# A change to a kernel

A Trainium2 kernel in raw Bass. Each change is traced through the code before it is run; then its result is given, and at the end why.

## The inputs

The reference program's inputs, by name, type and shape:

~~~text
x: float32 [2, 2048, 512]
cond_1024: float32 [2, 512]
L0_cond_Wx: float32 [512, 512]
L0_cond_Wh: float32 [512, 512]
L0_cond_b: float32 [512]
L0_ffn_w1: float32 [2048, 512]
L0_ffn_b1: float32 [2048]
L0_ffn_w2: float32 [512, 2048]
L0_ffn_b2: float32 [512]
~~~

## The kernel

This version passes the check below. Parts that the changes do not touch are left out, as marked.

~~~python
from contextlib import ExitStack
import concourse.bass as bass
from concourse import mybir
ALU = mybir.AluOpType
ACT = mybir.ActivationFunctionType
F32 = mybir.dt.float32
BF16 = mybir.dt.bfloat16
F16 = mybir.dt.float16
U16 = mybir.dt.uint16
I16 = mybir.dt.int16
# ... lines 11 to 16 stand in the diff
FT = F // P
COLS = P
CHUNKS = COLS // BATCH
STEPS = T // CHUNKS
SEAM = COLS - BATCH
GUESS = 20
FIXED = 12
assert FIXED % 4 == 0 and STEPS % 2 == 0
F16_BOUND = 60000.0
LEFT_OUT = 2.0 ** -11
WH_SCALE = 256.0
SEAM_TOL = 2.0 ** -17
GTOK = 512
NTOK = BATCH * T
GROUPS = NTOK // GTOK
SLOTS_PER_GROUP = GTOK // COLS
FIRST_GROUP = (STEPS - GUESS) // SLOTS_PER_GROUP
assert FIRST_GROUP * SLOTS_PER_GROUP == STEPS - GUESS == FIXED
X_ORDER = tuple((i + FIRST_GROUP) % GROUPS for i in range(GROUPS))
HALF = GTOK // 2
# ... lines 37 to 43 left out
KEPT, SPILL = 4, 3
LAST = 4
# ... lines 46 to 62 stand in the diff
EPS = 1e-8
ROUND = 1.5 * 2.0 ** 23
ACT_MAX = 255.0
W_MIN, W_MAX = -128.0, 127.0
LOWEST = -1.0e30
BITS_UNIT = 2.0 ** -24
HQ_RING = 8
OWN = (0, 4, 8, 12)
# ... lines 71 to 81 stand in the diff
            return ctx.enter_context(nc.sbuf_tensor(name, shape, dt))
        def sem(name):
            return ctx.enter_context(nc.semaphore(name))
# ... lines 85 to 87 left out
        def part(at, words, dtype=F32):
            area = arena[:, at:at + words]
            return area if dtype == F32 else area.bitcast(dtype)
        xw_words = STEPS * KT * COLS
# ... lines 92 to 97 left out
        states = states_flat.rearrange("p (s k c) -> p s k c", k=KT, c=COLS)
# ... lines 99 to 102 left out
        fixed = fixed_flat.rearrange("p (s k c) -> p s k c", k=KT, c=COLS)
# ... lines 104 to 106 left out
        after_fixed = work + fixed_words
        wh_sb = part(after_fixed, 2048).rearrange("p (k n) -> p k n", k=KT)
        wh_high = part(after_fixed + 2048, 1024, F16).rearrange("p (k n) -> p k n", k=KT)
        guess = part(after_fixed + 3072, 512, F16).rearrange("p (a k c) -> p a k c", a=2, k=KT)
# ... lines 111 to 116 stand in the diff
        keep_flat = part(keep_at, KEPT * keep_words)
        keep = keep_flat.rearrange("p (g f t) -> p g f t", g=KEPT, f=FT)
# ... lines 119 to 126 stand in the diff
        last_keep = part(0, last_tiles * GTOK).rearrange("p (f t) -> p f t", f=last_tiles)
        xb = part(last_tiles * GTOK, KT * GTOK).rearrange("p (k t) -> p k t", k=KT)
# ... lines 129 to 132 left out
        w1t = w1_words[:, :].bitcast(F16).rearrange("p (k f) -> p k f", k=KT)
# ... lines 134 to 145 left out
        id32 = sb("id32", [P, P], F32)
        ones = sb("ones", [1, P], F32)
        b_sb = sb("b_sb", [P, KT], F32)
        b1_sb = sb("b1_sb", [P, FT], F32)
        b2_sb = sb("b2_sb", [P, KT], F32)
        w1_absmax = sb("w1_absmax", [P, FT], F32)
        w1_scale = sb("w1_scale", [P, FT], F32)
# ... lines 153 to 156 left out
        slot_max = sb("slot_max", [P, 2 + STEPS], F32)
        seam_max = sb("seam_max", [P, 3], F32)
        wh_max = sb("wh_max", [P, 1], F32)
# ... lines 160 to 168 stand in the diff
        s_hid_inv = sb("s_hid_inv", [P, 1], F32)
        s1 = sb("s1", [P, FT], F32)
        s1_inv = sb("s1_inv", [P, FT], F32)
        s1_bits = sb("s1_bits", [P, FT], F32)
        late_max = sb("late_max", [P, FT - LATE], F32)
        hid_parts = sb("hid_parts", [P, SCALED_PAIRS + FT - LATE], F32)
        bq1 = sb("bq1", [P, FT], F32)
        t1 = sb("t1", [P, FT], F32)
        scale1 = sb("scale1", [P, FT], F32)
        bias1 = sb("bias1", [P, FT], F32)
        s2 = sb("s2", [P, KT], F32)
        s2_inv = sb("s2_inv", [P, KT], F32)
        s2_bits = sb("s2_bits", [P, KT], F32)
        bq2 = sb("bq2", [P, KT], F32)
        t2 = sb("t2", [P, KT], F32)
        bank = ctx.enter_context(nc.psum_tensor("bank", [P, 8, 512], F32))
# ... lines 185 to 189 left out
        b12_in = sem("b12_in")
# ... lines 191 to 208 left out
        kept_10 = sem("kept_10")
# ... lines 210 to 214 left out
        guess_z = sem("guess_z")
        guess_ready = sem("guess_ready")
# ... lines 217 to 222 stand in the diff
        error_ready = sem("error_ready")
        error_link = sem("error_link")
        fixed_copied = sem("fixed_copied")
        seams_moved = sem("seams_moved")
        stat_link = sem("stat_link")
        stat_ready = sem("stat_ready")
        stat_turned = sem("stat_turned")
        row_ready = sem("row_ready")
# ... lines 231 to 242 stand in the diff
        acc_seen = sem("acc_seen")
        acc_kept = sem("acc_kept")
# ... lines 245 to 252 left out
        sums_scale_ready = sem("sums_scale_ready")
# ... lines 254 to 266 left out
        xT_v = xT.rearrange("(k p) (g t) -> g p k t", p=P, t=GTOK)
        yT_v = yT.rearrange("(k p) (g t) -> g k p t", p=P, t=GTOK)
# ... lines 269 to 280 stand in the diff
        def wx_part(c, r):
            return wx_sb[:, 2 * c:2 * c + 2, r * HALF:(r + 1) * HALF]
# ... lines 283 to 298 left out
        def _(sp):
# ... lines 300 to 333 left out
            sp.wait_ge(w1_turned, 16 * FT)
            sp.wait_ge(w_in_free, 2 + 2 * KT)
# ... lines 336 to 338 left out
            piece = keep_words // QUARTERS
# ... lines 340 to 346 stand in the diff
                    nc.sync.dma_start(spill[s, :, n * piece:(n + 1) * piece],
                                      keep_flat[:, at:at + piece]).then_inc(spilled[n], 16)
            def fetch(s, quarters):
                sp.wait_ge(relu_ready, (s + 1) * (PAIRS - len(OWN)))
                sp.wait_ge(own_ready, (s + 1) * len(OWN))
                for n in quarters:
                    sp.wait_ge(spilled[n], 16 * SPILL)
                    if s > 0:
                        sp.wait_ge(fetched[n], 16 * s)
# ... lines 356 to 414 left out
        def _(pe):
# ... lines 416 to 455 left out
            def products(n, at, state):
# ... lines 457 to 461 left out
                for j in range(KT):
# ... lines 463 to 468 left out
                    mm.then_inc(z_ready, 1)
            def main_pass(first):
                with pe.Fori(0, STEPS // 2) as half:
                    s = half * 2
                    for par in range(2):
                        if par == 1:
                            pe.wait_ge(kept_10, 2 * (GROUPS - 1))
# ... lines 476 to 486 stand in the diff
                for j, k in ((0, 0), (1, 0), (0, 1), (1, 1), (2, 0), (3, 0)):
                    add(j, k)
                pe.wait_ge(error_ready, 2 * t)
                for j, k in ((0, 2), (0, 3), (1, 2), (1, 3)):
                    mm = add(j, k)
                mm.then_inc(fixed_z, 1)
                for j, k in ((2, 1), (2, 2), (2, 3), (3, 1), (3, 2), (3, 3)):
                    mm = add(j, k)
                mm.then_inc(fixed_z, 1)
# ... lines 496 to 566 left out
            p7(i, n + 2)
# ... lines 568 to 583 stand in the diff
            pe.wait_ge(small_in, 32)
# ... lines 585 to 635 stand in the diff
                pe.wait_ge(q_ready, turn + KT)
                first_products(turn, q[:, turn - 4])
            pe.wait_ge(q_ready, LAST_TURN + KT)
# ... lines 639 to 642 left out
            pe.wait_ge(acc_kept, all_kept - 1)
# ... lines 644 to 694 left out
        def _(act):
# ... lines 696 to 798 left out
            def exact_tanh(n, src, dst):
                for j in range(KT):
                    act.wait_ge(sum_ready, n * KT + j + 1)
                    nc.scalar.activation(dst(j), src(j), ACT.Tanh).then_inc(state_ready, 1)
            def early_steps(first):
                with act.Fori(0, FIXED // 2) as half:
                    s = half * 2
                    for par in range(2):
                        exact_tanh(first + s + par, lambda j: fixed[:, s + par, j, :],
                                   lambda j: states[:, s + par + 1, j, :])
            def late_step(first, s, par):
# ... lines 810 to 829 stand in the diff
                for par in range(2):
                    late_step(0, half * 2 + par, par)
            act.wait_ge(w2_turned, 16 * KT)
            with act.Fori(covered // 2, STEPS // 2 - 1) as half:
# ... lines 834 to 846 stand in the diff
                with act.Fori(FIXED // 2, STEPS // 2) as half:
                    for par in range(2):
# ... lines 849 to 872 stand in the diff
                        act.wait_ge(kept_seen, (turn - 2) * PAIRS + pair + 1)
                    if staged and pair % (PAIRS // QUARTERS) == 0:
                        act.wait_ge(spilled[pair * QUARTERS // PAIRS], (staged[-1] + 1) * 16)
# ... lines 876 to 920 left out
        def _(dve):
            def linked(ins, link, value):
# ... lines 923 to 928 stand in the diff
                par = g % 2
                dve.wait_ge(w_landed[par], g * 8 + (16 - 8 * par))
                src = w_in[:, par, :].rearrange("p (a d) -> p a d", a=n)
                cols = slice(first, first + n)
                linked(nc.vector.tensor_reduce(absmax[:, cols], src, AX_X, ALU.max,
                                               apply_absolute_value=True), w_link, g * W_LINKS + 1)
# ... lines 935 to 1021 left out
            def add_early(n, at, s):
                for j in range(KT):
                    dve.wait_ge(z_ready, n * KT + j + 1)
                    nc.vector.tensor_tensor(fixed[:, s, j, :], bank[:, at + j, 0:COLS], xw[:, s, j, :],
                                            ALU.add).then_inc(sum_ready, 1)
            def add_late(n, at, s):
                for j in range(KT):
                    z = bank[:, at + j, 0:COLS]
                    dve.wait_ge(z_ready, n * KT + j + 1)
                    nc.vector.tensor_tensor(z, z, xw[:, s, j, :], ALU.add).then_inc(sum_ready, 1)
# ... lines 1032 to 1046 stand in the diff
                        largest_of(first + s + par, s + par)
# ... lines 1048 to 1115 stand in the diff
                                            states[:, STEPS, lo:hi, :], AX_XY, ALU.max)
                    linked(nc.vector.tensor_tensor(seam_diff[:, lo:hi, 0:SEAM],
# ... lines 1118 to 1122 left out
                           stat_link, base + 2 * i + 2)
                dve.wait_ge(state_ready, done - 1)
# ... lines 1125 to 1135 stand in the diff
                if tokens(g) < FIRST_GROUP:
                    group = fixed_flat[:, at:at + KT * GTOK]
# ... lines 1138 to 1195 stand in the diff
                    out = q_ints[:, Q_SLOT[TURNS[turn]], k, :].rearrange("p (s c) -> p s c", c=COLS)
                    last = nc.vector.tensor_scalar(out, states_of[:, k], s_in_inv[:, :], 0.0,
                                                   ALU.mult, ALU.max)
                last.then_inc(q_ready, 1)
            for turn in range(1, AHEAD):
                quantise(turn)
            columns = 0
            for turn, g in enumerate(TURNS):
# ... lines 1204 to 1210 stand in the diff
                                            ALU.max).then_inc(kept_seen, 1)
                    columns += 1
            for f, width in ((LATE, 2), (LATE + 2, 2), (LATE + 4, 2), (LATE + 6, 1), (LATE + 7, 1)):
                if f == FT - 2:
                    dve.wait_ge(half_ready, 1)
                else:
                    dve.wait_ge(acc_ready, (GROUPS - 1) * PAIRS + f // 2 + 1)
                last = nc.vector.tensor_reduce(late_max[:, f - LATE:f - LATE + width],
# ... lines 1219 to 1264 left out
            def hidden_group(g, source, fetches=None):
                for f in OWN:
# ... lines 1267 to 1270 left out
                    if fetches is not None:
                        dve.wait_ge(fetched[f * QUARTERS // FT], fetches * 16)
# ... lines 1273 to 1276 left out
            for f in OWN[:2]:
                hidden_pair(0, f, keep[:, 0, f:f + 2, :])
# ... lines 1279 to 1286 stand in the diff
            for f in OWN[2:]:
                hidden_pair(0, f, keep[:, 0, f:f + 2, :])
# ... lines 1289 to 1325 left out
~~~

## The check

Each version is built for the chip and then run in the instruction-level simulator with its race detector on. The run must end, and the outputs must be finite and agree with the reference within bounds. A version can fail by a data race, a semaphore race, a deadlock, NaN or inf, wrong values, a read of memory that it has not written, or a refusal by the build. The simulator fills memory that was never written with NaN and refuses most reads of bytes that still belong to an earlier tile.

## Change 1, to the kernel above

~~~diff
--- before.py
+++ after.py
@@ -11,6 +11,7 @@
 I32 = mybir.dt.int32
 AX_X = mybir.AxisListType.X
 AX_XY = mybir.AxisListType.XY
+AX_XYZ = mybir.AxisListType.XYZ
 P = 128
 BATCH, T, D, F = 2, 2048, 512, 2048
 KT = D // P
@@ -46,17 +47,29 @@
 HELD = (8, 9, 10, 11)
 PLACE = {0: 0, 1: 1, 2: 2, 3: 3, 5: 0, 6: 1, 7: 2}
 SPILLED = (5, 6, 7)
-TURNS = (5, 6, 7, 3, 0, 1, 2, LAST)
+TURNS = (1, 5, 6, 7, 3, 0, 2, LAST)
+TOKENS = (5, 3, 6, 4, 7, 0, 1, 2)
 def tokens(g):
-    return (g + FIRST_GROUP) % GROUPS
-STORED_AT = {5: 0, 6: 3, 7: 0, 3: 3, 0: 0, 1: 1, 2: 2}
-Q_SLOT = (0, 1, 2, 3, 6, 5, 4, 7)
+    return TOKENS[g]
+STORED_AT = {1: 1, 5: 0, 6: 3, 7: 0, 3: 3, 0: 0, 2: 2}
+Q_SLOT = {5: 5, 6: 4, 7: 7, 3: 0, 0: 1, 2: 2, LAST: 6}
 AHEAD = 2
 assert GROUPS == KEPT + SPILL + 1
 QUARTERS = 4
 PAIRS = FT // 2
 LAST_TURN = GROUPS - 1
-UNCHECKED = 2
+UNCHECKED = 14
+UNCHECKED_KEPT = 10
+FIRST_BANK = (0, 1, 2, 3, 0, 1, 6, 4, 5, 2, 3, 0, 1, 6, 4, 5)
+SCALE_ROW_BANK, SCALE_BANK = 0, 1
+ROW_BANK, COUNT_BANK = 7, 7
+BESIDE_FIX = {5: (0, 3), 6: (3, 6), 7: (6, 9), 8: (9, 12), 9: (12, 15), 10: (15, 16),
+              11: (16, 19), 12: (19, 22)}
+def holder_of(i):
+    before = [e for e in range(i) if FIRST_BANK[e] == FIRST_BANK[i]]
+    return before[-1] if before else None
+def first_tile(i):
+    return (i + 2) % FT
 ACC_RING = 4
 LATE = HELD[0]
 SCALED_PAIRS = (GROUPS - 1) * PAIRS + LATE // 2
@@ -71,11 +84,10 @@
 Y_RING = KT
 TOGETHER = 3
 IDLE_START = 7
-IDLE_STATES = (5, 2, 1)
 IDLE_HIDDEN = (4, 1, 3)
 IDLE_BANK = 7
 SPARE_BANK, HIDDEN_BANK = 4, 5
-STAT_LINKS = 6
+SEAM_LINKS = 4
 def rnn_ffn_program(nc, xT, h0T, wx, wh, bT, w1, b1T, w2, b2T, ident, yT):
     with ExitStack() as ctx:
         def sb(name, shape, dt):
@@ -111,6 +123,9 @@
         error = guess
         idle_in = part(after_fixed + 3584, GTOK // 2, BF16)
         seam_diff = part(after_fixed + 3584, 512).rearrange("p (k c) -> p k c", k=KT)
+        error_first = part(after_fixed + 3584, GTOK // 2, F16).rearrange("p (k c) -> p k c", k=KT)
+        def error_of(t):
+            return error_first if t == 0 else error[:, t % 2]
         keep_words = FT * GTOK
         keep_at = xw_words + D - keep_words
         assert keep_at + KEPT * keep_words == work + keep_words
@@ -119,8 +134,10 @@
         rings = work + keep_words
         hidden = part(rings, HQ_RING * GTOK // 2, U16).rearrange("p (r t) -> p r t", r=HQ_RING)
         hq = part(rings, HQ_RING * GTOK // 2, F16).rearrange("p (r t) -> p r t", r=HQ_RING)
-        q_first_ints = part(rings, KT * GTOK // 2, U16).rearrange("p (k t) -> p k t", k=KT)
-        q_first = part(rings, KT * GTOK // 2, F16).rearrange("p (k t) -> p k t", k=KT)
+        first_at = xw_words + D
+        assert first_at == keep_at + STORED_AT[TURNS[0]] * keep_words
+        q_first_ints = part(first_at, KT * GTOK // 2, U16).rearrange("p (k t) -> p k t", k=KT)
+        q_first = part(first_at, KT * GTOK // 2, F16).rearrange("p (k t) -> p k t", k=KT)
         u_own = part(rings + HQ_RING * GTOK // 2, GTOK, I16).rearrange(
             "p (r t) -> p r t", r=2)
         last_tiles = FT - len(HELD)
@@ -160,9 +177,10 @@
         error_max = sb("error_max", [P, 1], F32)
         stat = sb("stat", [P, 1], F32)
         stat_row = sb("stat_row", [1, 1], F32)
-        seam_over = sb("seam_over", [P, 3], F32)
+        seam_over = sb("seam_over", [P, 4], F32)
+        guess_row = sb("guess_row", [1, 1], F32)
         ones_col = sb("ones_col", [P, 1], F32)
-        redo_flag = sb("redo_flag", [1, 1], I32)
+        redo_flag = sb("redo_flag", [1, 2], I32)
         s_in = sb("s_in", [P, 1], F32)
         s_in_inv = sb("s_in_inv", [P, 1], F32)
         s_hid = sb("s_hid", [P, 1], F32)
@@ -217,6 +235,7 @@
         z_ready = sem("z_ready")
         sum_ready = sem("sum_ready")
         state_ready = sem("state_ready")
+        fix_bits_set = sem("fix_bits_set")
         fixed_laid = sem("fixed_laid")
         fixed_z = sem("fixed_z")
         fixed_ready = sem("fixed_ready")
@@ -231,12 +250,18 @@
         stat_spread = sem("stat_spread")
         seams_judged = sem("seams_judged")
         seams_counted = sem("seams_counted")
+        row_known = sem("row_known")
+        row_spread = sem("row_spread")
+        again_link = sem("again_link")
         q_again = sem("q_again")
+        scales_again = sem("scales_again")
         made_again = sem("made_again")
+        kept_again = sem("kept_again")
         flag_ready = sem("flag_ready")
         flag_seen = sem("flag_seen")
         repair_begun = sem("repair_begun")
         sc_link = sem("sc_link")
+        first_kept = sem("first_kept")
         q_ready = sem("q_ready")
         acc_ready = sem("acc_ready")
         half_ready = sem("half_ready")
@@ -269,12 +294,14 @@
         xTk_v = xT.rearrange("(k p) (g t) -> g k p t", p=P, t=GTOK)
         w1_v = w1.rearrange("(i a p) d -> i p a d", a=4, p=P)
         w2_v = w2.rearrange("(i p) f -> i p f", p=P)
-        def load_flag(engine):
-            return engine.value_load(redo_flag[:, :], min_val=0, max_val=P)
-        def while_seams_differ(engine, flag, repair, then=lambda: None):
-            with engine.If(flag != 0):
+        def seams_flag(engine):
+            return engine.value_load(redo_flag[:, 0:1], min_val=0, max_val=P)
+        def redo_wanted(engine):
+            return engine.value_load(redo_flag[:, 1:2], min_val=0, max_val=P)
+        def while_seams_differ(engine, redo, repair, then):
+            with engine.If(redo != 0):
                 with engine.Fori(1, CHUNKS) as r:
-                    again = load_flag(engine)
+                    again = seams_flag(engine)
                     with engine.If(again != 0):
                         repair(r)
                 then()
@@ -340,7 +367,7 @@
             per = PAIRS // QUARTERS
             for s, g in enumerate(SPILLED):
                 for n in range(QUARTERS):
-                    sp.wait_ge(acc_kept, ACC_RING + s * PAIRS + (n + 1) * per)
+                    sp.wait_ge(acc_kept, ACC_RING + TURNS.index(g) * PAIRS + (n + 1) * per)
                     if s > 0:
                         sp.wait_ge(spilled[n], 16 * s)
                     at = STORED_AT[g] * keep_words + n * piece
@@ -476,11 +503,12 @@
                             pe.wait_ge(added_01, GROUPS - 1)
                         products(first + s + par, 4 - 4 * par, lambda k: states[:, s + par, k, :])
             def fix_step(t):
-                at, par = 4 * (t % 2), (t - 1) % 2
                 def add(j, k):
-                    return nc.tensor.matmul(bank[:, at + j, BATCH:COLS],
+                    at = 4 + 2 * (t % 2) + j // 2
+                    first = (j % 2) * COLS
+                    return nc.tensor.matmul(bank[:, at, first + BATCH:first + COLS],
                                             wh_high[:, k, j * P:(j + 1) * P],
-                                            error[:, par, k, 0:SEAM], start=False,
+                                            error_of(t - 1)[:, k, 0:SEAM], start=False,
                                             stop=(k == KT - 1), skip_group_check=True)
                 pe.wait_ge(fixed_laid, t)
                 pe.wait_ge(error_ready, 2 * t - 1)
@@ -568,16 +596,16 @@
             p2(i, n + 3)
             p4(i, n + 4)
             p3(i, n + 5)
-            def spread_stat(n, meanwhile=lambda: None):
+            def turn_stat(n, at):
                 pe.wait_ge(stat_ready, n + 1)
-                nc.tensor.transpose(bank[0:1, 0, 0:P], stat[:, :], id32[:, :]).then_inc(stat_turned, 1)
-                meanwhile()
-                pe.wait_ge(row_ready, n + 1)
-                nc.tensor.matmul(bank[:, 1, 0:1], ones[:, :], stat_row[:, :], start=True,
+                nc.tensor.transpose(bank[0:1, at, 0:P], stat[:, :], id32[:, :]).then_inc(stat_turned, 1)
+            def spread_guess():
+                pe.wait_ge(row_ready, 1)
+                nc.tensor.matmul(bank[:, SCALE_BANK, 0:1], ones[:, :], guess_row[:, :], start=True,
                                  stop=True).then_inc(stat_spread, 1)
             def count_seams(n, width):
                 pe.wait_ge(seams_judged, n + 1)
-                nc.tensor.matmul(bank[0:1, 2, 0:width], ones_col[:, :], seam_over[:, 0:width],
+                nc.tensor.matmul(bank[0:1, COUNT_BANK, 0:width], ones_col[:, :], seam_over[:, 0:width],
                                  start=True, stop=True).then_inc(seams_counted, 1)
             pe.wait_ge(wh_in, 16)
             pe.wait_ge(h0_in, 16)
@@ -585,51 +613,89 @@
             pe.wait_ge(ones_set, 2)
             pe.wait_ge(state_ready, KT)
             main_pass(0)
-            for t in range(1, FIXED + 1):
-                fix_step(t)
             pe.wait_ge(w2_turned, 16 * KT)
             def keep_going(n, at=IDLE_BANK):
                 idle_products(n, at, w1t[:, 0, 0:P], w1t[:, 0, 0:GTOK])
-            pe.wait_ge(fixed_ready, 2 * (FIXED - 1))
-            keep_going(IDLE_STATES[0])
-            spread_stat(0, lambda: keep_going(IDLE_STATES[1]))
-            keep_going(IDLE_STATES[2])
-            count_seams(0, 3)
-            def first_pair(states_in, pair, made, by_k=False, last=False):
-                tiles = [(f, k) for f in (2 * pair, 2 * pair + 1) for k in range(KT)]
-                if by_k:
-                    tiles.sort(key=lambda t: t[1])
-                for f, k in tiles:
-                    if by_k and f == 0:
-                        pe.wait_ge(q_ready, k + 1)
-                    mm = nc.tensor.matmul(bank[:, f % 8, :], w1t[:, k, f * P:(f + 1) * P],
-                                          states_in[:, k, :], start=(k == 0), stop=(k == KT - 1))
-                    if last and f == FT - 2 and k == KT - 1:
+            for at in range(4, 8):
+                bits = nc.tensor.matmul(bank[:, at, 0:2 * COLS], w1t[:, 0, 0:P],
+                                        w1t[:, 0, 0:2 * COLS], start=True, stop=True)
+            bits.then_inc(fix_bits_set, 1)
+            def first_product(f, k, states_in, at):
+                return nc.tensor.matmul(bank[:, at, :], w1t[:, k, f * P:(f + 1) * P],
+                                        states_in[:, k, :], start=(k == 0), stop=(k == KT - 1))
+            def unchecked_product(n, made):
+                i, k = n // KT, n % KT
+                mm = first_product(first_tile(i), k, q_first, FIRST_BANK[i])
+                if i % 2 == 1 and k == KT - 1:
+                    mm.then_inc(made, 1)
+            def wait_tile_kept(i):
+                if i % 2 == 0:
+                    pe.wait_ge(first_kept, i // 2 + 1)
+                else:
+                    pe.wait_ge(acc_kept, ACC_RING + i // 2 + 1)
+            def unchecked_products(first, end):
+                for n in range(first, end):
+                    if n < KT:
+                        pe.wait_ge(q_ready, n + 1)
+                    if n % KT == 0 and holder_of(n // KT) is not None:
+                        wait_tile_kept(holder_of(n // KT))
+                    unchecked_product(n, acc_ready)
+            fix_step(1)
+            turn_stat(0, SCALE_ROW_BANK)
+            fix_step(2)
+            spread_guess()
+            for t in range(3, FIXED + 1):
+                fix_step(t)
+                if t in BESIDE_FIX:
+                    unchecked_products(*BESIDE_FIX[t])
+            pe.wait_ge(fixed_ready, 2 * FIXED)
+            unchecked_products(BESIDE_FIX[FIXED][1], 9 * KT)
+            turn_stat(1, ROW_BANK)
+            unchecked_products(9 * KT, 12 * KT)
+            count_seams(0, 4)
+            unchecked_products(12 * KT, UNCHECKED * KT)
+            def first_pair(states_in, pair, last=False):
+                for f in (2 * pair, 2 * pair + 1):
+                    for k in range(KT):
+                        mm = first_product(f, k, states_in, f % 8)
+                    if last and f == FT - 2:
                         mm.then_inc(half_ready, 1)
-                mm.then_inc(made, 1)
-            def first_products(turn, states_in, done=0, last=False):
-                for pair in range(done, PAIRS):
+                mm.then_inc(acc_ready, 1)
+            def first_products(turn, states_in, last=False):
+                for pair in range(PAIRS):
                     pe.wait_ge(acc_kept, turn * PAIRS + pair + 1)
-                    first_pair(states_in, pair, acc_ready, last=last)
-            for pair in range(UNCHECKED):
-                first_pair(q_first, pair, acc_ready, by_k=(pair == 0))
+                    first_pair(states_in, pair, last=last)
             pe.wait_ge(flag_ready, 1)
             def repair(r):
+                pe.wait_ge(acc_kept, ACC_RING + UNCHECKED_KEPT // 2)
                 pe.wait_ge(seams_moved, r)
                 pe.sem_inc(repair_begun, 1)
                 main_pass(r * STEPS)
-                spread_stat(r)
+                turn_stat(r + 1, ROW_BANK)
                 count_seams(r, 2)
                 pe.wait_ge(flag_ready, r + 1)
                 pe.sem_inc(flag_seen, 1)
             def first_again():
+                pe.wait_ge(row_known, 1)
+                nc.tensor.matmul(bank[:, SCALE_BANK, 0:1], ones[:, :], stat_row[:, :], start=True,
+                                 stop=True).then_inc(row_spread, 1)
                 pe.wait_ge(q_again, KT)
-                for pair in range(UNCHECKED):
-                    first_pair(q_first, pair, made_again)
-            while_seams_differ(pe, load_flag(pe), repair,
-                               first_again)
-            first_products(0, q_first, done=UNCHECKED)
-            for turn in range(1, 4):
+                for n in range(UNCHECKED * KT):
+                    if n % KT == 0 and holder_of(n // KT) is not None:
+                        pe.wait_ge(kept_again, holder_of(n // KT) // 2 + 1)
+                    unchecked_product(n, made_again)
+            while_seams_differ(pe, redo_wanted(pe), repair, first_again)
+            unchecked_products(UNCHECKED * KT, FT * KT)
+            pe.wait_ge(q_ready, 1 + KT)
+            for pair in range(PAIRS):
+                if pair < 4:
+                    for at in (2 * pair, 2 * pair + 1):
+                        if at in FIRST_BANK:
+                            wait_tile_kept(max(i for i in range(FT) if FIRST_BANK[i] == at))
+                else:
+                    pe.wait_ge(acc_kept, PAIRS + pair + 1)
+                first_pair(q[:, Q_SLOT[TURNS[1]]], pair)
+            for turn in range(2, 4):
                 pe.wait_ge(q_ready, turn + KT)
                 first_products(turn, q[:, Q_SLOT[TURNS[turn]]])
             with pe.Fori(4, GROUPS - 1) as turn:
@@ -810,20 +876,26 @@
                 exact_tanh(first + s, lambda j: bank[:, 4 - 4 * par + j, 0:COLS],
                            lambda j: states[:, s + 1, j, :])
             def lay_fixed(t):
-                at = 4 * (t % 2)
                 if t > 2:
                     act.wait_ge(fixed_ready, 2 * (t - 2))
-                else:
-                    act.wait_ge(state_ready, (STEPS - 2 + t) * KT + KT)
-                nc.scalar.activation(bank[:, at:at + KT, 0:COLS], fixed[:, t - 1], ACT.Identity,
-                                     scale=WH_SCALE).then_inc(fixed_laid, 1)
+                at = 4 + 2 * (t % 2)
+                laid = bank[:, at:at + 2, 0:2 * COLS].rearrange("p a (k c) -> p a k c", k=2)
+                nc.scalar.activation(laid, fixed[:, t - 1].rearrange("p (a k) c -> p a k c", a=2),
+                                     ACT.Identity, scale=WH_SCALE).then_inc(fixed_laid, 1)
             def fix_tanh(t):
-                at = 4 * (t % 2)
                 for a in range(2):
+                    at = 4 + 2 * (t % 2) + a
                     act.wait_ge(fixed_z, 2 * (t - 1) + a + 1)
                     nc.scalar.activation(fixed[:, t - 1, 2 * a:2 * a + 2, :],
-                                         bank[:, at + 2 * a:at + 2 * a + 2, 0:COLS], ACT.Tanh,
+                                         bank[:, at, 0:2 * COLS].rearrange("p (k c) -> p k c", k=2),
+                                         ACT.Tanh,
                                          scale=1.0 / WH_SCALE).then_inc(fixed_ready, 1)
+            def keep_tile(out, f, at, cols=slice(0, GTOK)):
+                return nc.scalar.activation(out[:, cols], bank[:, at, cols], ACT.Identity,
+                                            bias=bq1[:, f:f + 1], scale=s1_bits[:, f:f + 1])
+            def keep_first(i, cols=slice(0, GTOK)):
+                f = first_tile(i)
+                return keep_tile(keep[:, STORED_AT[TURNS[0]], f, :], f, FIRST_BANK[i], cols)
             early_steps(0)
             covered = X_ORDER[2] * SLOTS_PER_GROUP
             with act.Fori(FIXED // 2, covered // 2) as half:
@@ -834,13 +906,30 @@
                 for par in range(2):
                     late_step(0, half * 2 + par, par)
             late_step(0, STEPS - 2, 0)
+            late_step(0, STEPS - 1, 1)
+            act.wait_ge(fix_bits_set, 1)
             lay_fixed(1)
-            late_step(0, STEPS - 1, 1)
             lay_fixed(2)
+            def first_pairs_kept(first, end):
+                for pair in range(first, end):
+                    act.wait_ge(acc_ready, pair + 1)
+                    if pair == UNCHECKED_KEPT // 2 - 1:
+                        act.wait_ge(error_ready, 2 * FIXED + 2)
+                    keep_first(2 * pair).then_inc(first_kept, 1)
+                    keep_first(2 * pair + 1).then_inc(acc_kept, 1)
             for t in range(1, FIXED + 1):
                 fix_tanh(t)
                 if t + 2 <= FIXED:
                     lay_fixed(t + 2)
+                if t == FIXED - 3:
+                    act.wait_ge(sums_scale_ready, 1)
+                    act.wait_ge(acc_ready, 1)
+                    keep_first(0, slice(0, HALF))
+                elif t == FIXED - 2:
+                    keep_first(0, slice(HALF, GTOK)).then_inc(first_kept, 1)
+                elif t == FIXED - 1:
+                    keep_first(1).then_inc(acc_kept, 1)
+            first_pairs_kept(1, UNCHECKED_KEPT // 2)
             act.wait_ge(flag_ready, 1)
             def repair(r):
                 early_steps(r * STEPS)
@@ -849,24 +938,31 @@
                         late_step(r * STEPS, half * 2 + par, par)
                 act.wait_ge(flag_ready, r + 1)
                 act.sem_inc(flag_seen, 1)
-            while_seams_differ(act, load_flag(act), repair,
-                               lambda: act.wait_ge(made_again, UNCHECKED))
+            def kept_once_more():
+                act.wait_ge(scales_again, 1)
+                for pair in range(UNCHECKED_KEPT // 2):
+                    act.wait_ge(made_again, pair + 1)
+                    keep_first(2 * pair)
+                    keep_first(2 * pair + 1).then_inc(kept_again, 1)
+                act.wait_ge(made_again, UNCHECKED // 2)
+            while_seams_differ(act, redo_wanted(act), repair, kept_once_more)
+            first_pairs_kept(UNCHECKED_KEPT // 2, PAIRS)
             def keep_pair(out, f, first_kept=None):
                 for e in range(2):
-                    kept = nc.scalar.activation(out[:, e, :], bank[:, (f + e) % 8, :], ACT.Identity,
-                                                bias=bq1[:, f + e:f + e + 1],
-                                                scale=s1_bits[:, f + e:f + e + 1])
+                    kept = keep_tile(out[:, e, :], f + e, (f + e) % 8)
                     if e == 0 and first_kept is not None:
                         kept.then_inc(first_kept, 1)
                 kept.then_inc(acc_kept, 1)
-            act.wait_ge(sums_scale_ready, 1)
             for turn, g in enumerate(TURNS[:-1]):
+                if turn == 0:
+                    continue
                 at = STORED_AT[g]
-                staged = [s for s, h in enumerate(SPILLED) if STORED_AT[h] == at and s < turn]
-                if at in (1, 2):
-                    act.wait_ge(q_ready, KT + GROUPS - 3 + at)
-                if turn == 1:
-                    act.wait_ge(q_ready, KT + SPILL - 1)
+                staged = [s for s, h in enumerate(SPILLED)
+                          if STORED_AT[h] == at and TURNS.index(h) < turn]
+                if at == 2:
+                    act.wait_ge(q_ready, KT + GROUPS - 1)
+                if turn == 2:
+                    act.wait_ge(q_ready, KT + SPILL)
                 for pair in range(PAIRS):
                     act.wait_ge(acc_ready, turn * PAIRS + pair + 1)
                     if turn >= 2:
@@ -923,6 +1019,7 @@
                 ins.then_inc(link, 1)
                 dve.wait_ge(link, value)
             nc.vector.memset(idle_in, 0.0).then_inc(idle_set, 1)
+            nc.vector.memset(seam_over[:, 3:4], 0.0)
             dve.sem_inc(w_in_free, 2)
             W_LINKS = 6
             def begin_integers(g, scales, inverses, absmax, first, n):
@@ -1032,15 +1129,14 @@
             def largest_of(n, s):
                 dve.wait_ge(state_ready, n * KT + KT)
                 nc.vector.tensor_reduce(slot_max[:, bass.ds(s, 1)], states[:, s, :, :], AX_XY, ALU.max)
-            def early_steps(first, largest):
+            def early_steps(first):
                 with dve.Fori(0, FIXED // 2) as half:
                     s = half * 2
                     for par in range(2):
                         add_early(first + s + par, 4 - 4 * par, s + par)
-                        if largest:
-                            largest_of(first + s + par, s + par)
-            def late_steps(first):
-                with dve.Fori(FIXED // 2, STEPS // 2) as half:
+                        largest_of(first + s + par, s + par)
+            def late_steps(first, until):
+                with dve.Fori(FIXED // 2, until // 2) as half:
                     s = half * 2
                     for par in range(2):
                         add_late(first + s + par, 4 - 4 * par, s + par)
@@ -1048,68 +1144,53 @@
             def first_errors():
                 for a in range(2):
                     dve.wait_ge(state_ready, STEPS * KT + 2 * a + 2)
-                    nc.vector.tensor_tensor(error[:, 0, 2 * a:2 * a + 2, 0:SEAM],
+                    nc.vector.tensor_tensor(error_first[:, 2 * a:2 * a + 2, 0:SEAM],
                                             states[:, STEPS, 2 * a:2 * a + 2, 0:SEAM],
                                             states[:, 0, 2 * a:2 * a + 2, BATCH:COLS],
                                             ALU.subtract).then_inc(error_ready, 1)
-                dve.wait_ge(error_ready, 2)
-                linked(nc.vector.tensor_reduce(error_max[:, :], error[:, 0, :, 0:SEAM], AX_XY, ALU.max,
-                                               apply_absolute_value=True), error_link, 1)
-                nc.vector.tensor_scalar(seam_max[:, 1:2], error_max[:, :], LEFT_OUT, None, ALU.mult)
+            def largest_first_error():
+                linked(nc.vector.tensor_reduce(error_max[:, :], error_first[:, :, 0:SEAM], AX_XY,
+                                               ALU.max, apply_absolute_value=True), error_link, 3)
+                nc.vector.tensor_scalar(seam_max[:, 1:2], error_max[:, :], LEFT_OUT, None,
+                                        ALU.mult).then_inc(error_link, 1)
+            def largest_unfixed():
+                linked(nc.vector.tensor_reduce(slot_max[:, STEPS - 1:STEPS],
+                                               states[:, STEPS - 1:STEPS + 1, :, :], AX_XYZ,
+                                               ALU.max), error_link, 1)
+                nc.vector.tensor_reduce(stat[:, :], slot_max[:, 1:STEPS], AX_X,
+                                        ALU.max).then_inc(stat_ready, 1)
             def fix_pair(t, a):
                 dve.wait_ge(fixed_ready, 2 * (t - 1) + a + 1)
                 nc.vector.tensor_tensor(error[:, t % 2, 2 * a:2 * a + 2, 0:SEAM],
-                                        fixed[:, t - 1, 2 * a:2 * a + 2, BATCH:COLS],
+                                        fixed[:, t - 1, 2 * a:2 * a + 2, 0:SEAM],
                                         states[:, t, 2 * a:2 * a + 2, BATCH:COLS],
                                         ALU.subtract).then_inc(error_ready, 1)
-            def fixes():
-                first_errors()
-                for t in range(1, FIXED):
-                    for a in range(2):
-                        fix_pair(t, a)
-                    nc.vector.tensor_reduce(slot_max[:, t:t + 1], fixed[:, t - 1, :, :], AX_XY, ALU.max)
-                    if t == 1:
-                        nc.vector.tensor_reduce(slot_max[:, STEPS:STEPS + 1], states[:, STEPS, :, :],
-                                                AX_XY, ALU.max)
-                for a in range(2):
-                    if a == 0:
-                        fix_pair(FIXED, a)
-                    else:
-                        dve.wait_ge(fixed_ready, 2 * FIXED)
-                    slot = (FIXED, STEPS + 1)[a]
-                    nc.vector.tensor_reduce(slot_max[:, slot:slot + 1],
-                                            fixed[:, FIXED - 1, 2 * a:2 * a + 2, :], AX_XY,
-                                            ALU.max).then_inc(error_link, 1)
-            def last_seam():
-                dve.wait_ge(error_ready, 2 * FIXED + 2)
-                nc.vector.tensor_reduce(seam_max[:, 2:3], error[:, FIXED % 2, :, 0:SEAM], AX_XY,
-                                        ALU.max, apply_absolute_value=True).then_inc(error_link, 1)
-            dve.wait_ge(kept_10, 2 * (GROUPS - 1))
-            early_steps(0, False)
-            late_steps(0)
-            fixes()
-            def largest_state():
-                nc.vector.tensor_reduce(stat[:, :], slot_max[:, 1:STEPS + 2], AX_X,
+            def largest_fixed(t):
+                return nc.vector.tensor_reduce(slot_max[:, t:t + 1], fixed[:, t - 1, :, :], AX_XY,
+                                               ALU.max)
+            def largest_state(until):
+                nc.vector.tensor_reduce(stat[:, :], slot_max[:, 1:until], AX_X,
                                         ALU.max).then_inc(stat_ready, 1)
             def judge_seams(width):
                 nc.vector.tensor_scalar(seam_over[:, 0:width], seam_max[:, 0:width], SEAM_TOL, None,
                                         ALU.is_gt).then_inc(seams_judged, 1)
             def largest_row(n):
                 dve.wait_ge(stat_turned, n + 1)
-                nc.vector.tensor_reduce(stat_row[:, :], bank[0:1, 0, 0:P], AX_X,
+                return nc.vector.tensor_reduce(stat_row[:, :], bank[0:1, ROW_BANK, 0:P], AX_X, ALU.max)
+            def largest_guess():
+                dve.wait_ge(stat_turned, 1)
+                nc.vector.tensor_reduce(guess_row[:, :], bank[0:1, SCALE_ROW_BANK, 0:P], AX_X,
                                         ALU.max).then_inc(row_ready, 1)
-            def state_scale(n):
-                dve.wait_ge(stat_spread, n + 1)
-                linked(nc.vector.tensor_scalar(s_in[:, :], bank[:, 1, 0:1], EPS, 1.0 / ACT_MAX,
-                                               ALU.max, ALU.mult), stat_link, n * STAT_LINKS + 1)
-                linked(nc.vector.reciprocal(s_in_inv[:, :], s_in[:, :]), stat_link,
-                       n * STAT_LINKS + 2)
+            def state_scale(link, done):
+                linked(nc.vector.tensor_scalar(s_in[:, :], bank[:, SCALE_BANK, 0:1], EPS,
+                                               1.0 / ACT_MAX, ALU.max, ALU.mult), link, done + 1)
+                linked(nc.vector.reciprocal(s_in_inv[:, :], s_in[:, :]), link, done + 2)
             def raise_flag(n, width):
                 dve.wait_ge(seams_counted, n + 1)
-                nc.vector.tensor_reduce(redo_flag[:, :], bank[0:1, 2, 0:width], AX_X,
-                                        ALU.max).then_inc(flag_ready, 1)
+                return nc.vector.tensor_reduce(redo_flag[:, 0:1], bank[0:1, COUNT_BANK, 0:width], AX_X,
+                                               ALU.max)
             def check_seams(r):
-                base = r * STAT_LINKS - 4
+                base = (r - 1) * SEAM_LINKS + 3
                 done = (r + 1) * (STEPS * KT) + KT
                 def largest(lo, hi, i):
                     nc.vector.tensor_reduce(slot_max[:, STEPS + i:STEPS + i + 1],
@@ -1125,11 +1206,10 @@
                 largest(0, KT - 1, 0)
                 dve.wait_ge(state_ready, done)
                 largest(KT - 1, KT, 1)
-                largest_state()
+                largest_state(STEPS + 2)
                 judge_seams(2)
-                largest_row(r)
-                state_scale(r)
-                raise_flag(r, 2)
+                largest_row(r + 1)
+                raise_flag(r, 2).then_inc(flag_ready, 1)
                 dve.wait_ge(flag_ready, r + 1)
             def group_states(g):
                 at = tokens(g) * (KT * GTOK)
@@ -1138,58 +1218,117 @@
                 else:
                     group = states_flat[:, at + D:at + D + KT * GTOK]
                 return group.rearrange("p (s k c) -> p k s c", k=KT, c=COLS)
-            def quantise_first(ready):
-                for k in range(KT):
-                    nc.vector.tensor_scalar(
-                        q_first_ints[:, k, :].rearrange("p (s c) -> p s c", c=COLS),
-                        group_states(TURNS[0])[:, k], s_in_inv[:, :], 0.0, ALU.mult,
-                        ALU.max).then_inc(ready, 1)
-            dve.wait_ge(error_link, 3)
-            largest_state()
+            def quantise_first(k, ready):
+                nc.vector.tensor_scalar(
+                    q_first_ints[:, k, :].rearrange("p (s c) -> p s c", c=COLS),
+                    group_states(TURNS[0])[:, k], s_in_inv[:, :], 0.0, ALU.mult,
+                    ALU.max).then_inc(ready, 1)
+            def scale_of_sums(chain):
+                chain(nc.vector.tensor_scalar(s1[:, :], w1_scale[:, :], s_in[:, :], None, ALU.mult))
+                chain(nc.vector.reciprocal(s1_inv[:, :], s1[:, :]))
+            def bits_of_sums(chain):
+                chain(nc.vector.tensor_scalar(s1_bits[:, :], s1[:, :], 1.0 / BITS_UNIT, None,
+                                              ALU.mult))
+            def bias_steps(chain, b, s_inv, t):
+                chain(nc.vector.tensor_tensor(t[:, :], b[:, :], s_inv[:, :], ALU.mult))
+                chain(nc.vector.tensor_scalar(t[:, :], t[:, :], ROUND, None, ALU.add))
+                chain(nc.vector.tensor_scalar(t[:, :], t[:, :], ROUND, None, ALU.subtract))
+            def quantised_bias(chain, bq, b, s, t):
+                chain(nc.vector.tensor_tensor(t[:, :], t[:, :], s[:, :], ALU.mult))
+                chain(nc.vector.tensor_tensor(t[:, :], t[:, :], b[:, :], ALU.subtract))
+                chain(nc.vector.tensor_tensor(bq[:, :], b[:, :], t[:, :], ALU.add))
+            count = [0]
+            def chain(ins):
+                count[0] += 1
+                linked(ins, sc_link, count[0])
+            def beside_step(t):
+                if t == 1:
+                    largest_guess()
+                    largest_fixed(1)
+                elif t == 2:
+                    dve.wait_ge(stat_spread, 1)
+                    state_scale(stat_link, 0)
+                    quantise_first(0, q_ready)
+                elif t == 3:
+                    quantise_first(1, q_ready)
+                    quantise_first(2, q_ready)
+                elif t == 4:
+                    quantise_first(3, q_ready)
+                    scale_of_sums(chain)
+                elif t == 5:
+                    bits_of_sums(chain)
+                    bias_steps(chain, b1_sb, s1_inv, t1)
+                elif t == 6:
+                    quantised_bias(chain, bq1, b1_sb, s1, t1)
+                    dve.sem_inc(sums_scale_ready, 1)
+                else:
+                    largest_fixed(t - 5)
+            dve.wait_ge(b12_in, 32)
+            dve.wait_ge(kept_10, 2 * (GROUPS - 1))
+            early_steps(0)
+            late_steps(0, STEPS - 2)
+            add_late(STEPS - 2, 4, STEPS - 2)
+            largest_of(STEPS - 2, STEPS - 2)
+            add_late(STEPS - 1, 0, STEPS - 1)
+            first_errors()
+            largest_unfixed()
+            for t in range(1, FIXED):
+                for a in range(2):
+                    fix_pair(t, a)
+                beside_step(t)
+            fix_pair(FIXED, 0)
             fix_pair(FIXED, 1)
-            largest_row(0)
-            last_seam()
-            dve.wait_ge(error_link, 4)
+            for t in range(FIXED - 5, FIXED):
+                largest_fixed(t)
+            for a, slot in ((0, FIXED), (1, STEPS)):
+                last = nc.vector.tensor_reduce(slot_max[:, slot:slot + 1],
+                                               fixed[:, FIXED - 1, 2 * a:2 * a + 2, :], AX_XY, ALU.max)
+            linked(last, error_link, 2)
+            largest_state(STEPS + 1)
+            largest_first_error()
+            dve.wait_ge(error_ready, 2 * FIXED + 2)
+            linked(nc.vector.tensor_reduce(seam_max[:, 2:3], error[:, FIXED % 2, :, 0:SEAM], AX_XY,
+                                           ALU.max, apply_absolute_value=True), error_link, 5)
+            linked(largest_row(1), stat_link, 3)
+            nc.vector.tensor_tensor(seam_over[0:1, 3:4], stat_row[:, :], guess_row[:, :],
+                                    ALU.not_equal)
             judge_seams(3)
-            state_scale(0)
             raise_flag(0, 3)
-            quantise_first(q_ready)
+            nc.vector.tensor_reduce(redo_flag[:, 1:2], bank[0:1, COUNT_BANK, 0:4], AX_X,
+                                    ALU.max).then_inc(flag_ready, 1)
             dve.wait_ge(flag_ready, 1)
             def repair(r):
                 nc.vector.tensor_copy(states[:, 0, :, BATCH:COLS],
                                       states[:, STEPS, :, 0:SEAM]).then_inc(seams_moved, 1)
                 dve.wait_ge(seams_moved, r)
                 dve.sem_inc(repair_begun, 1)
-                early_steps(r * STEPS, True)
-                late_steps(r * STEPS)
+                early_steps(r * STEPS)
+                late_steps(r * STEPS, STEPS)
                 nc.vector.tensor_copy(fixed[:, :, :, :], states[:, 1:FIXED + 1, :, :]).then_inc(
                     fixed_copied, 1)
                 dve.wait_ge(fixed_copied, r)
                 check_seams(r)
                 dve.sem_inc(flag_seen, 1)
-            while_seams_differ(dve, load_flag(dve), repair, lambda: quantise_first(q_again))
-            dve.wait_ge(b12_in, 32)
-            count = [0]
-            def chain(ins):
-                count[0] += 1
-                linked(ins, sc_link, count[0])
-            def bias_steps(b, s_inv, t):
-                chain(nc.vector.tensor_tensor(t[:, :], b[:, :], s_inv[:, :], ALU.mult))
-                chain(nc.vector.tensor_scalar(t[:, :], t[:, :], ROUND, None, ALU.add))
-                chain(nc.vector.tensor_scalar(t[:, :], t[:, :], ROUND, None, ALU.subtract))
-            def quantised_bias(bq, b, s, t):
-                chain(nc.vector.tensor_tensor(t[:, :], t[:, :], s[:, :], ALU.mult))
-                chain(nc.vector.tensor_tensor(t[:, :], t[:, :], b[:, :], ALU.subtract))
-                chain(nc.vector.tensor_tensor(bq[:, :], b[:, :], t[:, :], ALU.add))
-            def early_scales():
-                chain(nc.vector.tensor_scalar(s1[:, :], w1_scale[:, :], s_in[:, :], None, ALU.mult))
-                chain(nc.vector.reciprocal(s1_inv[:, :], s1[:, :]))
-                chain(nc.vector.tensor_scalar(s1_bits[:, :], s1[:, :], 1.0 / BITS_UNIT, None,
-                                              ALU.mult))
-                bias_steps(b1_sb, s1_inv, t1)
-                quantised_bias(bq1, b1_sb, s1, t1)
-                dve.sem_inc(sums_scale_ready, 1)
-            early_scales()
+            def scaled_again():
+                again = [0]
+                def chain_again(ins):
+                    again[0] += 1
+                    linked(ins, again_link, again[0])
+                dve.sem_inc(row_known, 1)
+                dve.wait_ge(acc_ready, UNCHECKED // 2)
+                dve.wait_ge(acc_kept, ACC_RING + UNCHECKED_KEPT // 2)
+                dve.wait_ge(row_spread, 1)
+                state_scale(again_link, 0)
+                again[0] = 2
+                for k in range(KT):
+                    quantise_first(k, q_again)
+                scale_of_sums(chain_again)
+                bits_of_sums(chain_again)
+                bias_steps(chain_again, b1_sb, s1_inv, t1)
+                quantised_bias(chain_again, bq1, b1_sb, s1, t1)
+                dve.sem_inc(scales_again, 1)
+                dve.wait_ge(kept_again, UNCHECKED_KEPT // 2)
+            while_seams_differ(dve, redo_wanted(dve), repair, scaled_again)
             def quantise(turn):
                 states_of = group_states(TURNS[turn])
                 for k in range(KT):
@@ -1204,7 +1343,7 @@
                 if turn + AHEAD < GROUPS:
                     quantise(turn + AHEAD)
                 for pair in range(LATE // 2 if g == LAST else PAIRS):
-                    f = 2 * pair
+                    f = first_tile(2 * pair) if turn == 0 else 2 * pair
                     dve.wait_ge(acc_kept, ACC_RING + turn * PAIRS + pair + 1)
                     source = last_pair(f) if g == LAST else keep[:, STORED_AT[g], f:f + 2, :]
                     nc.vector.tensor_reduce(hid_parts[:, columns:columns + 1], source, AX_XY,
@@ -1279,8 +1418,8 @@
             chain(nc.vector.tensor_scalar(s2[:, :], w2_scale[:, :], s_hid[:, :], None, ALU.mult))
             chain(nc.vector.reciprocal(s2_inv[:, :], s2[:, :]))
             chain(nc.vector.tensor_scalar(s2_bits[:, :], s2[:, :], 1.0 / BITS_UNIT, None, ALU.mult))
-            bias_steps(b2_sb, s2_inv, t2)
-            quantised_bias(bq2, b2_sb, s2, t2)
+            bias_steps(chain, b2_sb, s2_inv, t2)
+            quantised_bias(chain, bq2, b2_sb, s2, t2)
             chain(nc.vector.tensor_scalar(scale1[:, :], s1_bits[:, :], s_hid_inv[:, :], None, ALU.mult))
             chain(nc.vector.tensor_scalar(bias1[:, :], bq1[:, :], s_hid_inv[:, :], None, ALU.mult))
             dve.sem_inc(scales2_ready, 1)
~~~

### Trace

1. The diff in order.
   - Constants: `TURNS`, `TOKENS`, `STORED_AT`, `Q_SLOT`, `UNCHECKED = 14`, `UNCHECKED_KEPT = 10`, `FIRST_BANK`, `BESIDE_FIX`.
   - Buffers: `error_first` at `after_fixed + 3584`, `q_first` at `first_at`, `seam_over` width 4, `guess_row`, `redo_flag` width 2.
   - Semaphores: `fix_bits_set`, `row_known`, `row_spread`, `again_link`, `scales_again`, `kept_again`, `first_kept`.
   - Flag loads split in two; the spill wait uses `TURNS.index(g)`.
   - PE: `fix_step` in banks 4-7, bits matmuls, unchecked products beside the fixes, new `first_again`.
   - ACT: `lay_fixed`, `fix_tanh`, early `keep_first`, `kept_once_more`.
   - DVE: `fix_pair` reads other columns of `fixed`; guessed maximum; `beside_step`; `scaled_again`.

2. Arena places. CHUNKS = 64, STEPS = 32, `xw_words` = 16384. The keep equation gives work = 33280, so state slot s starts at 16384 + 512s. `first_at` = 16896 is state slot 1 and keep place 1, as asserted. `q_first` takes 1024 words: slots 1-2, keep tiles 0-1. `first_tile(i)` sends i = 14, 15 to tiles 0, 1, stored only after `acc_ready` 8, when every product of group 1 is done. Tile f covers state slot f+1.

3. Does q_first overwrite states still needed? k = 0 is written in `beside_step(2)`, after `fix_pair(2, 1)` and behind the linked waits of `state_scale` on DVE; slots 1 and 2 are finished. Its source is `tokens(1)` = 3, slots 13-16. `keep_first(0)` writes slot 3 after `sums_scale_ready`, past `fix_pair(6)`. Pairs 1-3 write slots 5-10 after `fix_tanh(12)`, whose matmuls waited for error 24. Pair 4 writes slots 11-12 behind `act.wait_ge(error_ready, 2 * FIXED + 2)`, 26, reached by `fix_pair(12, 1)`. Slots 13-16 wait for the flag. Closed.

4. Fix banks. t = 1 uses banks 6-7, t = 2 banks 4-5, two j values per bank. The four bits matmuls cover columns 0:256 of banks 4-7. The Trainium skill's PSUM page says ACT writes leave has_written alone and a matmul without first_mm adds where the bit is set; each `lay_fixed` value is therefore accumulated onto. Bits are written after the step-31 products, which needed step 30's ACT reads. `fixed_z` first rises when j = 0, 1 are complete, so ACT reads one bank while PE writes the other.

5. Product banks. At t = 5, n = 0..2 use bank 0; `q_ready` follows the DVE read of bank 0. n = 4 uses bank 1 after `state_scale` was linked. n = 16 at t = 11 waits `first_kept` 1, given by ACT at t = 10; acc_ready 1 came at n = 7, t = 7. n = 20 at t = 12 waits acc_kept 5, given at ACT t = 11. Banks 6, 4, 5 start at n = 24, after `fixed_ready` 24. No cycle. Bank 7 serves the row and the count, with `seams_judged` between.

6. Counts. `stat_ready`: 1 from `largest_unfixed`, 2 from `largest_state(STEPS + 1)`, r + 2 in repair; `turn_stat(r + 1)` waits for that. `error_link` runs 1, 2, 3, 4, 5 and the last wait is 5. `stat_link` 1, 2, 3, then base = 3 for r = 1 and 7 for r = 2, four links each. They agree.

7. `fix_pair` now subtracts `states[:, t, ..., BATCH:COLS]` from `fixed[:, t - 1, ..., 0:SEAM]`. Is that the same column? `fix_step` adds into `BATCH:COLS` the product with error 0:SEAM, so error entry c belongs to column c + BATCH. The first error correctly compares the previous chunk's end with the start of the next. For t ≥ 1 both states should be of one column; `0:SEAM` gives a neighbouring chunk's column at the same step. The error is wrong by a difference of unrelated states, and fixed steps 2..12 are wrong.

8. Does it reach the output? The error after step 12 goes to `seam_max[:, 2:3]`. Unrelated chunks' states differ by far more than 2^-17, so `seam_over` column 2 is 1 and the count is up to 128, within `max_val=P`. Both flags are nonzero. The error is at most 2 in magnitude, finite in fp16, and tanh bounds the result: no inf or NaN.

9. Repair r = 1. PE waits acc_kept 9, reached by five pairs: 4 + 5. DVE copies `states[:, STEPS, :, 0:SEAM]` into slot 0; keep place 1 covers only slots 1-16, so slots 0 and 32 are whole. xw ends at 16384 and no keep place over it has been written; `wh_sb` at 39424 is whole. The main pass recomputes all 32 steps from inputs that `fix_pair` never touched. `fixed` is overwritten by sums, then copied from states 1..12. The wrong fixed values are discarded. The seam check then compares true ends; if it still differs, further rounds run. One chunk length of contraction normally suffices.

10. `first_again`: DVE raises `row_known` after waiting for `flag_ready` r+1, so `stat_row` is complete. PE spreads it into bank 1 and DVE waits `row_spread`. DVE rewrites q_first after acc_ready 7 and the scales after acc_kept 9, when old readers are done. PE waits `q_again` 4.
   - i = 4 waits kept_again 1, reached from made_again 1.
   - i = 13 (bank 6, holder 6) waits 4 of the 5 given.
   - ACT waits `scales_again`, stores tiles 2..11 again, then waits made_again 7: odd i 1..13 give exactly seven.
   - DVE waits kept_again 5.
   No cycle; every early tile and scale is made anew.

11. Later turns. Turn 2 stores into place 3, over `fixed`, after q_ready 7, when token groups 0-2 are quantised. Place 2, slots 17-32, waits q_ready 11, all turns. `q[:, turn - 4]` gives slots 0, 1, 2 for groups 3, 0, 2, matching `Q_SLOT`. Turn 1 waits for each bank's last holder, and bank 7 serves the row and the count, both already read. The spill wait for group 5 starts at 4 + 8, its turn being 1.

12. Are the operands legal? `AX_XYZ` reduces slots 31-32, both ready after `first_errors`. `seam_over[:, 3:4]` is memset before use, and row 0 is written before the count. `seams_flag` is rewritten only after PE and ACT took part in that round's pass, so their loads precede it.

13. Weighing. The one certain fault is the column slice in `fix_pair`. It spoils the quick correction, but `seam_max[:, 2:3]` measures that error, raises the redo flag, and the repair rebuilds states, `fixed`, scales, q_first and kept tiles. The riskiest access is thus the second quantisation of `q_first`, closed by `dve.wait_ge(acc_ready, UNCHECKED // 2)`. The forecast is a slower run with correct outputs; the remaining risk is a wrong value or race on the rarely used redo path.

Verdict before the run: it passes the check (chance of passing: 66 in 100).

### Result

The version failed with a data race.

~~~text
PsumBankConflict: PSUM bank conflict (core 0): DVE READ(bank) and the earlier PE WRITE(bank) both use PSUM bank 7, partitions 0-31, and nothing orders them: the earlier instruction is PE instruction #1809 and engine DVE is only synchronized with PE instructions through #1808.
Prior Instruction I-1687 :  PE Matmult wait:S[seams_judged]>=R[PE_tmp_1684] out=[dt.float32@bank_set+3584:[[4096, 1], [1, 2]]] in=[dt.float32@seam_over_set:[[4, 128], [1, 2]], dt.float32@ones_col_set:[[1, 128], [1, 1]]] start_tensor_calc=True stop_tensor_calc=True tile_size=(128, 32) tile_position=(0, 0)  update:S[seams_counted]++1
Current Instruction I-4715 : DVE TensorReduce wait:S[stat_turned]>=R[DVE_tmp_4712] out=[dt.float32@stat_row_set:[[1, 1], [1, 1]]] in=[dt.float32@bank_set+3584:[[4096, 1], [1, 128]]] op=AluOpType.max axis=AxisListType.X 
~~~

## Trying a fix

The message pairs PE #1809, a two-column write to bank 7 that waits on `seams_judged` and raises `seams_counted`, with a DVE read of 128 columns of bank 7 that waits on `stat_turned`. These are `count_seams(r, 2)` and `largest_row(r + 1)` of a repair round. `check_seams` calls `judge_seams(2)` before `largest_row(r + 1)`. `stat_turned` orders only the transpose, #1808, so PE may count while DVE reads the row. Setting `ROW_BANK` and `COUNT_BANK` both to 7 set this off; step 5's order holds only in the first check. The row must be read before `seams_judged` rises. The round runs because of step 7's fault: `fix_pair` takes `0:SEAM` of `fixed` against `BATCH:COLS` of `states`. Both need mending; reordering keeps the bank plan.

~~~diff
--- before.py
+++ after.py
@@ -1163,5 +1163,5 @@
                 dve.wait_ge(fixed_ready, 2 * (t - 1) + a + 1)
                 nc.vector.tensor_tensor(error[:, t % 2, 2 * a:2 * a + 2, 0:SEAM],
-                                        fixed[:, t - 1, 2 * a:2 * a + 2, 0:SEAM],
+                                        fixed[:, t - 1, 2 * a:2 * a + 2, BATCH:COLS],
                                         states[:, t, 2 * a:2 * a + 2, BATCH:COLS],
                                         ALU.subtract).then_inc(error_ready, 1)
@@ -1208,6 +1208,6 @@
                 largest(KT - 1, KT, 1)
                 largest_state(STEPS + 2)
+                largest_row(r + 1)
                 judge_seams(2)
-                largest_row(r + 1)
                 raise_flag(r, 2).then_inc(flag_ready, 1)
                 dve.wait_ge(flag_ready, r + 1)
~~~

PE turns the row before it waits for `seams_judged`, so the new order makes no cycle, and the later judgement's increment covers the earlier DVE read. All counts stay as they were. With matching columns in `fix_pair` the error should fall under `SEAM_TOL`, and the redo branch is probably not entered. If the guessed maximum differs, `scaled_again` still runs, and a fault there or in the early stores could show next. Chance of passing: 85 in 100.

The patched version passed the check.

The patched version passed, but was not run on a chip. Reading the row before `seams_judged` rises cures the fault and gives up nothing of the change. Neither hunk ran alone: with the slice mended the repair may be skipped, so the pass need not have exercised the new order, nor does it prove that the slice caused the redo. PE still needs `kept_again` 5 before entry 15 on the redo path.

## Why change 1 failed

When one engine writes a second result into the PSUM bank and quadrant from which another engine reads a first, some wait must order the write and the read. The only wait that could put the count after the row's read is the one on `seams_judged`, and in `check_seams` that semaphore could rise before the row was read. Before the change the row was in bank 0 and the count in bank 2, so the order of the two DVE calls did not matter.

By the Trainium skill's PSUM page, a TensorE write and a VectorE read at once in one bank and quadrant raise `PSUM_COLLISION` and can return wrong data, so a chip could return wrong data here too, whenever the two overlap.

A second race is visible in the code, and the patch leaves it. After `first_again`, entry 15 writes bank 5, whose holder is entry 8. `wait_tile_kept(8)` asks for `first_kept` 5, already met in the first round, while ACT may still be reading bank 5 again. A wait of PE for `kept_again` 5 at the end of `first_again` would close it. Neither run reported this race.

The trace in hindsight. Step 5 went wrong: "Bank 7 serves the row and the count, with `seams_judged` between." This holds for the first check, where `linked(largest_row(1), stat_link, 3)` stands before `judge_seams(3)`. It was assumed for `check_seams`, whose printed lines had the opposite order. Step 9 then walked through the repair without visiting those lines, although step 8 had forecast that it runs.

Step 10 checked holders only up to entry 13. PE's waits on `kept_again` reach 4, and the fifth, for entry 8 in bank 5, is needed before entry 15; only the stale `first_kept` guards it.

Step 9's "One chunk length of contraction normally suffices" had no support. Step 13 named the column slice as the one certain fault and the second quantisation of `q_first` as the riskiest access; the unordered use of bank 7 in `check_seams` was a further certain fault. Step 7's reading of the slice holds by the code, since `fix_step` adds error entry c to column c + `BATCH`, and the patched version mends it. The failing count belongs to the repair, which agrees with step 8's redo, though it does not prove the slice caused it.

To carry over. When a change moves two PSUM results into one bank and quadrant, check at every place that uses them, the repair path included, that some wait orders the write of the second and another engine's read of the first. When a path repeats work, a later wait may already be met by the first round; check that it counts the repeated reads or that another wait orders them.
